# A change to a kernel

A Trainium2 kernel in Tile for eight cores. Each change is traced through the code before it is run; then its result is given, and at the end why.

## The inputs

From the reference program:

~~~python
kernel_name = 'mk_adaln_d1_jaxref_r4_478657'
~~~

The reference program's inputs, by name, type and shape, before any split over the cores:

~~~text
L0_attn_x: bfloat16 [8, 1024, 256]
L0_attn_W_in: bfloat16 [256, 512]
L0_attn_b_in: bfloat16 [512]
L0_attn_conv_w: bfloat16 [256, 1, 4]
L0_attn_conv_b: bfloat16 [256]
L0_attn_W_bc: bfloat16 [256, 32]
L0_attn_b_bc: bfloat16 [32]
L0_attn_W_dt: bfloat16 [256, 256]
L0_attn_b_dt: bfloat16 [256]
L0_attn_A_log: bfloat16 [256, 16]
L0_attn_D: bfloat16 [256]
L0_attn_W_out: bfloat16 [256, 256]
L0_attn_b_out: bfloat16 [256]
L0_attn_ln_g: bfloat16 [256]
L0_attn_ln_b: bfloat16 [256]
L0_ffn_ln_g: bfloat16 [256]
L0_ffn_ln_b: bfloat16 [256]
L0_ffn_aw1: bfloat16 [256, 1024]
L0_ffn_ab1: bfloat16 [1024]
L0_ffn_aw2: bfloat16 [1024, 256]
L0_ffn_ab2: bfloat16 [256]
L0_ffn_gate_w: bfloat16 [256, 6]
L0_ffn_gate_b: bfloat16 [6]
L0_ffn_ew1: bfloat16 [6, 256, 512]
L0_ffn_eb1: bfloat16 [6, 512]
L0_ffn_ew2: bfloat16 [6, 512, 256]
L0_ffn_eb2: bfloat16 [6, 256]
L0_ffn_gens: bfloat16 [4, 256, 256]
L0_ffn_gc_w: bfloat16 [512, 1]
L0_ffn_gc_b: bfloat16 [1]
L0_c: bfloat16 [8, 256]
L0_wmod: bfloat16 [256, 1536]
~~~

## The kernel

This version passes the check below. Parts that the changes do not touch are left out, as marked.

~~~python
import math
import concourse.bass as bass
import concourse.tile as tile
from concourse import masks, mybir
F32 = mybir.dt.float32
FH = mybir.dt.float16
BF = mybir.dt.bfloat16
A = mybir.AluOpType
AF = mybir.ActivationFunctionType
PSUM = bass.MemoryType.PSUM
CHUNKS = [256, 384, 256, 128]
LA = 2
GRP = 4
T = 1024
D = 256
E = 6
NS = 16
NG = 4
NQ = NS // NG
EPS = 1e-5
EXPM_SQ = 2
EXPM_Q = 6
# ... lines 23 to 28 left out
def kernel(tc, ins, outs):
    nc = tc.nc
    out = outs[0]
    I = {k[3:]: v for k, v in ins.items()}
    from contextlib import ExitStack
    with ExitStack() as es:
        const = es.enter_context(tc.tile_pool(name="const", bufs=1))
        work = es.enter_context(tc.tile_pool(name="work", bufs=1))
        ps = es.enter_context(tc.tile_pool(name="ps", bufs=1, space=PSUM))
        def ct(shape, dt, name):
            return const.tile(shape, dt, name=name)
        def row_bc(name, n, parts=128, eng=None):
            t = ct([parts, n], BF, "rb_" + name)
            src = I[name]
            ap = src[:] if len(src.shape) == 1 else src[:, :].rearrange("a b -> (a b)")
            (eng or nc.sync).dma_start(out=t[:], in_=ap[None, :].broadcast_to([parts, n]))
            return t
        def col(name, k, parts=128, eng=None):
            t = ct([parts, k], BF, "c_" + name)
            src = I[name]
            ap = src[:] if len(src.shape) == 1 else src[:, :].rearrange("a b -> (a b)")
            (eng or nc.sync).dma_start(out=t[:], in_=ap.rearrange("(k p) -> p k", p=parts))
            return t
        bounds = []
        t0 = 0
        for c in CHUNKS:
            bounds.append((t0, c))
            t0 += c
        assert t0 == T
        NC = len(CHUNKS)
# ... lines 59 to 102 stand in the diff
        nc.gpsimd.tensor_copy(idb[:], idf[:])
        ones = ct([1, 512], BF, "ones")
        nc.gpsimd.memset(ones[:], 1.0)
        ind5 = ct([5, 516], BF, "ind5")
        nc.gpsimd.memset(ind5[:], 1.0)
        nc.gpsimd.affine_select(
            out=ind5[:], in_=ind5[:], compare_op=A.is_ge, fill=0.0, base=-3, pattern=[[1, 516]], channel_multiplier=1
        )
        n1T = ct([128, 2, 4 + T], BF, "n1T")
        nc.gpsimd.memset(n1T[:, :, 0:4], 0.0)
        hlast = ct([128, 2, NQ, NG], BF, "hlast")
        def mm(shape, dt=F32, name="mm"):
            return ps.tile(shape, dt, name=name, tag="mm", bufs=2)
        def w_(shape, dt, name, bufs=1):
            return work.tile(shape, dt, name=name, tag=name, bufs=bufs)
        def rstd_of(mv, nt, name):
            rs = w_([128, nt], F32, "rs_" + name)
            nc.gpsimd.tensor_tensor(rs[:], mv[:, :, 1], epst[:].broadcast_to([128, nt]), A.add)
            nc.gpsimd.tensor_tensor(rs[:], rs[:], mhalf[:].broadcast_to([128, nt]), A.pow)
            return rs
        def stats(src, nt, name):
            st = w_([128, nt, 6], F32, "st_" + name)
            mv = w_([128, nt, 2], F32, "mv_" + name)
            for j in range(nt):
                nc.vector.bn_stats(st[:, j], src[j])
            for j in range(nt):
                nc.vector.bn_aggr(mv[:, j], st[:, j])
# ... lines 130 to 135 stand in the diff
                nc.tensor.matmul(
                    modc[:, i : i + 1], wmod[:, k, i * 128 : (i + 1) * 128], sc[:, k : k + 1],
                    start=(k == 0), stop=(k == 1),
                )
        mc = ct([128, 4], F32, "mc")
        wk = work.tile([128, 4, 2, D], BF, name="wk", tag="wb", bufs=1)
        bias5 = ct([5, D], BF, "bias5")
        F0 = {}
        def front_ln(ci):
            t0, tn = bounds[ci]
            nt = tn // 128
            j0 = t0 // 128
            mv = stats([xt[:, j0 + j, :] for j in range(nt)], nt, "1")
            F0[ci] = (mv, rstd_of(mv, nt, "1"))
        def front_n1(ci):
            t0, tn = bounds[ci]
            nt = tn // 128
            j0 = t0 // 128
            mv, rs = F0[ci]
            n1 = w_([128, nt, D], BF, "n1")
            for j in range(nt):
                nc.vector.tensor_scalar(
                    n1[:, j], xt[:, j0 + j], mv[:, j, 0:1], rs[:, j : j + 1], A.subtract, A.mult
                )
            pt = mm([128, 2, tn], BF, name="ptr")
            for j in range(nt):
                for k in range(2):
                    nc.tensor.transpose(pt[:, k, j * 128 : (j + 1) * 128], n1[:, j, k * 128 : (k + 1) * 128], idb[:])
            F0[ci] = pt
        def front_h(ci):
            t0, tn = bounds[ci]
            pt = F0[ci]
            for k in range(2):
# ... lines 169 to 189 stand in the diff
            s = S[ci]
            p = mm([32, tn], name="pbc")
            for k in range(2):
                nc.tensor.matmul(p[:], w_bc[:, k], s["xc"][:, k], start=(k == 0), stop=(k == 1))
            bc = w_([32, tn], BF, "bc")
            nc.vector.tensor_scalar(bc[:], p[:], b_bc[:, 0:1], None, A.add)
            bcd = nc.dram_tensor(f"bcd{ci}", [32, tn], BF)
            nc.sync.dma_start(out=bcd[:, :], in_=bc[:])
            s["bcd"] = bcd
        def front_gate(ci):
            t0, tn = bounds[ci]
            s = S[ci]
            sg = ct([128, 2, tn], BF, f"sg{ci}")
            for cti in range(2):
                p = mm([128, tn], name="pgate")
                cs = slice(D + cti * 128, D + (cti + 1) * 128)
                nc.tensor.matmul(p[:], bin5[0:1, cs], ones[:, 0:tn], start=True, stop=False)
                for k in range(2):
# ... lines 208 to 219 stand in the diff
                    nc.tensor.matmul(
# ... lines 221 to 229 stand in the diff
        def bcload(gi):
            ci, nq, cti = U[gi]
            t0, tn = bounds[ci]
            b = w_([128, 2, NG, tn], BF, "BC", 3)
            for q in range(2):
                r0 = q * 16 + nq * NG
                nc.sync.dma_start(
                    out=b[:, q].rearrange("p n t -> p (n t)"),
                    in_=S[ci]["bcd"][r0 : r0 + NG, :]
                    .rearrange("n t -> (n t)")[None, :]
                    .broadcast_to([128, NG * tn]),
                )
            UD[gi]["BC"] = UD[gi + 1]["BC"] = b
        def exps(gi):
            ci, nq, cti = U[gi]
            t0, tn = bounds[ci]
            dA = w_([128, NG, tn + 2], FH, "dA", 2 * GRP)
            nc.vector.memset(dA[:, :, 0:2], 0.0)
            for n in range(NG):
# ... lines 249 to 268 stand in the diff
            h = w_([128, NG, tn + 2], BF, "h", 2)
            d = UD[gi]
            nc.vector.tensor_tensor_scan(
                h[:].rearrange("p n t -> p (n t)"),
                d["dA"][:].rearrange("p n t -> p (n t)"),
                d["uB"][:].rearrange("p n t -> p (n t)"),
                0.0,
                A.mult,
                A.add,
            )
            d["h"] = h
        def carry(gi):
            ci, nq, cti = U[gi]
            if ci + 1 < NC:
                nc.gpsimd.tensor_copy(hlast[:, cti, nq], UD[gi]["h"][:, :, CHUNKS[ci] + 1])
        def gmul(gi):
            d = UD[gi]
            nc.vector.tensor_tensor(d["uB"][:, :, 2:], d["h"][:, :, 2:], d["BC"][:, 1], A.mult)
        def ysum(gi):
            ci, nq, cti = U[gi]
            t0, tn = bounds[ci]
            s = S[ci]
            if nq == 0:
                p = ps.tile([128, tn], F32, name="py", tag="py", bufs=2)
                s.setdefault("py", []).append(p)
                nc.tensor.matmul(p[:], diagd[:, cti], s["xc"][:, cti], start=True, stop=False)
            p = s["py"][cti]
            for n in range(NG):
                nc.tensor.matmul(
                    p[:], idb[:], UD[gi]["uB"][:, n, 2:], start=False, stop=(nq == NQ - 1 and n == NG - 1)
# ... lines 299 to 301 left out
        def late_loads():
# ... lines 303 to 316 left out
            nc.sync.dma_start(out=W["eb1"][:], in_=I["ffn_eb1"][:, :].rearrange("e (k p) -> p (e k)", p=128))
            W["ab2"] = row_bc("ffn_ab2", D, parts=1)
            W["gcr"] = row_bc("ffn_gc_w", 2 * D)
            W["gcb"] = row_bc("ffn_gc_b", 1, parts=1)
            W["eb2"] = ct([E, D], BF, "eb2")
            nc.sync.dma_start(out=W["eb2"][:], in_=I["ffn_eb2"][:, :])
            W["aw2"] = ct([128, 8, D], BF, "aw2")
            nc.sync.dma_start(out=W["aw2"][:], in_=I["ffn_aw2"][:, :].rearrange("(k p) m -> p k m", p=128))
        def late_loads2():
            W["aw1"] = ct([128, 2, 4 * D], BF, "aw1")
            nc.sync.dma_start(out=W["aw1"][:], in_=I["ffn_aw1"][:, :].rearrange("(k p) m -> p k m", p=128))
            W["ew1"] = ct([128, E, 2, 512], BF, "ew1")
            W["ew2"] = ct([128, E, 4, D], BF, "ew2")
            for e in range(E):
                nc.sync.dma_start(
                    out=W["ew1"][:, e], in_=I["ffn_ew1"][e, :, :].rearrange("(k p) m -> p k m", p=128)
                )
        def late_loads3():
            for e in range(E):
                nc.sync.dma_start(
                    out=W["ew2"][:, e], in_=I["ffn_ew2"][e, :, :].rearrange("(k p) m -> p k m", p=128)
                )
        P = {}
        modr = ct([128, 6, D], BF, "modr")
        def prep_mod():
            screp = ct([128, 2, 128], BF, "screp")
            nc.vector.tensor_copy(screp[:], sc[:, :, None].broadcast_to([128, 2, 128]))
            for i in range(1, 3):
                p = mm([128, 512], name="modp")
                for k in range(2):
# ... lines 347 to 353 stand in the diff
            nc.vector.tensor_scalar(sgn[:], row, 0.0, 2.0, A.is_ge, A.mult)
            nc.vector.tensor_scalar(sgn[:], sgn[:], -1.0, None, A.add)
            nc.vector.tensor_tensor(pos[:], row, sgn[:], A.mult)
            nc.vector.tensor_scalar(pos[:], pos[:], 0.25, None, A.max)
            nc.vector.tensor_tensor(pos[:], pos[:], sgn[:], A.mult)
            return pos
        def prep_tail():
            ga = clampsign(modr[:, 2], "ga")
            gb = clampsign(modr[:, 5], "gb")
            gag = ct([128, D], BF, "gag")
            gab = ct([128, D], BF, "gab")
            nc.vector.tensor_tensor(gag[:], ga[:], W["alng"][:], A.mult)
            nc.vector.tensor_tensor(gab[:], ga[:], W["alnb"][:], A.mult)
            cb1 = ct([128, D], BF, "cb1")
            nc.vector.tensor_scalar(cb1[:], modr[:, 4], 1.0, None, A.add)
# ... lines 369 to 371 left out
            P.update(gag=gag, gab=gab, cb1=cb1, gb=gb, fl=fl)
        def prep_z(part):
# ... lines 374 to 378 left out
            for m in range(4 * part, 4 * part + 4):
                nc.vector.tensor_tensor_reduce(
                    junk[:], aw2[:, m], gcr[:, 0:D], 1.0, 0.0, A.mult, A.add, vz[:, m : m + 1]
# ... lines 382 to 387 left out
            nc.vector.tensor_tensor_reduce(junk[0:1, :], W["ab2"][:], gcr[0:1, 0:D], 1.0, 0.0, A.mult, A.add, zb[:])
            zbb = ct([1, 1], BF, "zbb")
            nc.vector.tensor_tensor(zbb[:], zb[:], W["gcb"][:], A.add)
            ab2g = ct([1, D], BF, "ab2g")
            nc.vector.tensor_tensor(ab2g[:], W["ab2"][:], P["gb"][0:1, :], A.mult)
            P.update(vzb=vzb, zbb=zbb, ab2g=ab2g)
        def prep_aw2(half):
            aw2 = W["aw2"]
            hs = slice(half * 2, half * 2 + 2)
            nc.gpsimd.tensor_tensor(aw2[:, hs], aw2[:, hs], P["gb"][:, None, :].broadcast_to([128, 2, D]), A.mult)
        def expm():
            exbuf = work.tile([128, 8, 2, D], F32, name="exbuf", tag="every", bufs=1)
            slots = dict(eB=0, eBT=1, eB2T=2, eX=3, eXT=6, eY0=1, eYT0=7)
            slots.update({f"eX{q}": 4 + q % 2 for q in range(EXPM_Q)})
            def xt_(name):
                return exbuf[:, slots[name]]
            B = xt_("eB")
            BT = xt_("eBT")
            nc.vector.tensor_scalar(B, gens[:], 1.0 / (1 << EXPM_SQ), None, A.mult)
            def transp(dst, src):
                p = mm([128, 2, D], name="ptr32")
                for i in range(2):
                    for k in range(2):
# ... lines 411 to 417 stand in the diff
                    for k in range(2):
                        nc.tensor.matmul(
                            p[:, i], lT[:, k, i * 128 : (i + 1) * 128], r[:, k], start=(k == 0),
                            stop=(k == 1 and diag is None),
                        )
                    if diag is not None:
                        nc.tensor.matmul(
                            p[:, i, i * 128 : (i + 1) * 128], idf[:], diag, start=False, stop=True
                        )
                return p
# ... lines 428 to 442 stand in the diff
            yield
            for q in range(EXPM_Q - 2, -1, -1):
                p = prod(B2T, X, diag=cIs[q])
                X2 = xt_(f"eX{q}")
                nc.vector.scalar_tensor_tensor(X2, B, cf[2 * q + 1], p[:], A.mult, A.add)
                X = X2
                yield
# ... lines 450 to 452 left out
            for sidx in range(EXPM_SQ):
# ... lines 454 to 461 left out
                nc.scalar.copy(Y, prod(XT, X)[:])
                yield
                nc.scalar.copy(YT, prod(X, XT)[:])
                X, XT = Y, YT
                yield
            ev = work.tile([128, 8, 4 * D], BF, name="ev", tag="every", bufs=1)
            mine = send_[:].rearrange("p a b -> p (a b)")
            with tc.collective(replica_groups=[list(range(8))], shared_outs=[ev[:]], sems=1) as cc:
                (recv,) = cc.sems
                inc = cc.remote_dma_broadcast_einops(ev[:], mine, remote_sem=recv, repeat="R p f -> S p R f")
# ... lines 472 to 496 left out
        def ln_steps(ci):
            t0, tn = bounds[ci]
# ... lines 499 to 506 left out
                    nc.vector.tensor_tensor(y2[:, cti], s["py"][cti][:], s["sg"][:, cti], A.mult)
# ... lines 508 to 570 left out
            def l6():
# ... lines 572 to 574 left out
                for k in range(2):
                    nc.vector.tensor_scalar(
                        n4T[:, k], s["pt"][:, k], fl[:, k : k + 1], fl[:, 2 + k : 3 + k], A.mult, A.add
                    )
                s.update(n4T=n4T, base=x1)
            def l7():
                h2, x1 = s["h2"], s["x1"]
                nc.gpsimd.tensor_tensor(h2[:], h2[:], bcx(P["gb"]), A.mult)
                nc.gpsimd.tensor_tensor(x1[:], h2[:], x1[:], A.add)
            return [l0, l1, l2, l3, l4, l5, l6, l7]
        def ffn_fns(ci):
            t0, tn = bounds[ci]
            nt = tn // 128
            s = S[ci]
            def logits():
                n4T = s["n4T"]
                pl = mm([128, nt, 8], name="pl")
                for j in range(nt):
                    nc.tensor.matmul(pl[:, j, 0:E], ones[:, 0:128], W["gate_b"][:], start=True, stop=False)
                    for k in range(2):
                        nc.tensor.matmul(
                            pl[:, j, 0:E], n4T[:, k, j * 128 : (j + 1) * 128], W["gate_w"][:, k], start=False,
                            stop=(k == 1),
                        )
                lg = w_([128, nt, 8], F32, "lg")
                nc.gpsimd.memset(lg[:], -1e30)
                s["pl"], s["lg"] = pl, lg
            def route1():
                lg, pl = s["lg"], s["pl"]
                nc.vector.tensor_copy(lg[:, :, 0:E], pl[:, :, 0:E])
# ... lines 605 to 627 stand in the diff
                for j in range(nt):
                    nc.tensor.transpose(pw[:, j * 128 : (j + 1) * 128], wtk[:, j], idb[:])
                s["pw"] = pw
            def route3():
                wT = w_([E, tn], BF, "wT", 2)
                nc.vector.tensor_copy(wT[:], s["pw"][:])
                wd = nc.dram_tensor(f"wd{ci}", [E, tn], BF)
                nc.sync.dma_start(out=wd[:, :], in_=wT[:])
                wb = w_([128, E, tn], BF, "wb")
                nc.sync.dma_start(
                    out=wb[:].rearrange("p n t -> p (n t)"),
                    in_=wd[:, :].rearrange("n t -> (n t)")[None, :].broadcast_to([128, E * tn]),
                )
                s.update(wT=wT, wb=wb)
            def abel(lo, hi):
                for m in range(lo, hi):
                    if m == 0:
                        s["ha"] = work.tile([128, 8, tn], BF, name="ha", tag="ha", bufs=2)
                    p = ps.tile([128, tn], F32, name="phid", tag="hid", bufs=2)
                    for k in range(2):
                        nc.tensor.matmul(
                            p[:], W["aw1"][:, k, m * 128 : (m + 1) * 128], s["n4T"][:, k], start=(k == 0),
                            stop=(k == 1),
                        )
                    nc.scalar.activation(s["ha"][:, m], p[:], AF.Gelu, bias=W["ab1"][:, m : m + 1])
            def hid(e):
                he = work.tile([128, 4, tn], BF, name="he", tag="he", bufs=3)
                s.setdefault("he", {})[e] = he
                for m in range(4):
                    p = ps.tile([128, tn], F32, name="phid", tag="hid", bufs=2)
                    for k in range(2):
                        nc.tensor.matmul(
                            p[:], W["ew1"][:, e, k, m * 128 : (m + 1) * 128], s["n4T"][:, k], start=(k == 0),
                            stop=(k == 1),
                        )
                    nc.scalar.activation(he[:, m], p[:], AF.Gelu, bias=W["eb1"][:, e * 4 + m : e * 4 + m + 1])
            def wmul(e, eng=None):
                he = s["he"][e]
                (eng or nc.vector).tensor_tensor(
                    he[:], he[:], s["wb"][:, e][:, None, :].broadcast_to([128, 4, tn]), A.mult
                )
            def second(e):
# ... lines 670 to 682 left out
            def fin_m():
                mT = w_([128, 2, tn], BF, "mT")
                for i in range(2):
                    nc.scalar.copy(mT[:, i], s["pm"][i][:])
                s["mT"] = mT
                s["ot"] = w_([128, nt, D], BF, "ot", 2)
                s["tz"] = w_([128, nt, 3], F32, "tz", 2)
                s["pa"] = {}
            def fin_a(j):
                mT = s["mT"]
                ha = s["ha"]
# ... lines 694 to 705 left out
                nc.scalar.activation(tz[:, j, 0:1], pz[:], AF.Tanh, scale=0.5)
                s["pa"][j] = pa
            def fin_b(j):
                tz = s["tz"]
                pa = s["pa"][j]
                nc.vector.tensor_scalar(tz[:, j, 1:2], tz[:, j, 0:1], 0.5, 0.5, A.mult, A.add)
                nc.vector.tensor_scalar(tz[:, j, 2:3], tz[:, j, 0:1], -0.5, 0.5, A.mult, A.add)
                tmp = w_([128, D], BF, "tmp", 2)
                nc.vector.scalar_tensor_tensor(tmp[:], pa[:, 0], tz[:, j, 2:3], s["base"][:, j], A.mult, A.add)
                nc.vector.scalar_tensor_tensor(s["ot"][:, j], pa[:, 1], tz[:, j, 1:2], tmp[:], A.mult, A.add)
            def send():
                every = w_([128, 8, nt * D], BF, "every")
                mine = s["ot"][:].rearrange("p a b -> p (a b)")
                with tc.collective(replica_groups=[list(range(8))], shared_outs=[every[:]], sems=1) as cc:
                    (recv,) = cc.sems
                    inc = cc.remote_dma_broadcast_einops(every[:], mine, remote_sem=recv, repeat="R p f -> S p R f")
                    cc.wait_inc(recv, inc, acquire=[every[:]])
                for r in range(8):
                    nc.sync.dma_start(
                        out=out[r, t0 : t0 + tn, :].rearrange("(j p) d -> p j d", p=128),
                        in_=every[:, r].rearrange("p (j d) -> p j d", j=nt),
                    )
            class Fns:
                pass
            f = Fns()
            f.logits, f.route1, f.route2, f.route3 = logits, route1, route2, route3
# ... lines 732 to 842 stand in the diff
~~~

## The check

Each version is built for the chip and then run in the instruction-level simulator with its race detector on. The run must end, and the outputs must be finite and agree with the reference within bounds. A version can fail by a data race, a semaphore race, a deadlock, NaN or inf, wrong values, a read of memory that it has not written, or a refusal by the build. The simulator fills memory that was never written with NaN and refuses most reads of bytes that still belong to an earlier tile. Tile gives a tile its slot at its first write; tiles of one tag take their slots in the order in which the code first writes them, while other ready work may be reordered; a deadlock over slots is found when the kernel is built. The race detector takes semaphore waits and drains, with what follows from them, as order. Queue order serves between TensorE's matmuls and transposes, except in the row-tile case below; on another engine it does not order a compute instruction's write after an earlier compute instruction's read, whatever the distance. It also counts as data races, when nothing orders them, two engines on one PSUM bank and 32-partition quadrant, reads included; two matmuls from different row tiles of one tiling mode into one bank and quadrant; and two Pool instructions in which different Q7 cores both read or both write the same 16 partitions, the cores being counted from each operand's start partition. A wait on an engine's compute instruction covers its earlier compute instructions. Most reads of SBUF or PSUM bytes last written under another tensor's name are refused, padding included.

## Change 1, to the kernel above

~~~diff
--- before.py
+++ after.py
@@ -59,44 +59,56 @@
         S = [dict() for _ in CHUNKS]
         nt0 = CHUNKS[0] // 128
         sched = es.enter_context(tc.manual_schedule())
-        ccol = ct([128, 2], BF, "ccol")
-        nc.sync.dma_start(out=ccol[:], in_=I["c"][0, :].rearrange("(k p) -> p k", p=128))
         xt = ct([128, 8, D], BF, "xt")
         xr = I["attn_x"][0, :, :].rearrange("(j p) d -> p j d", p=128)
         nc.sync.dma_start(out=xt[:, 0:nt0, :], in_=xr[:, 0:nt0, :])
-        wmod = work.tile([128, 2, 6 * D], BF, name="wmod", tag="ha", bufs=2)
-        wmr = I["wmod"][:, :].rearrange("(k p) m -> p k m", p=128)
-        nc.sync.dma_start(out=wmod[:, :, 0 : 2 * D], in_=wmr[:, :, 0 : 2 * D])
+        ccol = ct([128, 2], BF, "ccol")
+        nc.scalar.dma_start(out=ccol[:], in_=I["c"][0, :].rearrange("(k p) -> p k", p=128))
         w_in = work.tile([128, 2, 2 * D], BF, name="w_in", tag="h2", bufs=1)
-        nc.sync.dma_start(out=w_in[:], in_=I["attn_W_in"][:, :].rearrange("(k p) m -> p k m", p=128))
+        winr = I["attn_W_in"][:, :].rearrange("(k p) m -> p k m", p=128)
+        nc.sync.dma_start(out=w_in[:, :, 0:D], in_=winr[:, :, 0:D])
         cwb = work.tile([128, D, 4], BF, name="cwb", tag="he", bufs=3)
         nc.sync.dma_start(
             out=cwb[:].rearrange("p c k -> p (c k)"),
             in_=I["attn_conv_w"][:, :, :].rearrange("c o k -> (c o k)")[None, :].broadcast_to([128, 4 * D]),
         )
+        wmod = work.tile([128, 2, 6 * D], BF, name="wmod", tag="ha", bufs=2)
+        wmr = I["wmod"][:, :].rearrange("(k p) m -> p k m", p=128)
+        nc.sync.dma_start(out=wmod[:, :, 0 : 2 * D], in_=wmr[:, :, 0 : 2 * D])
+        a_log = ct([128, 2, NS], BF, "a_log")
+        nc.scalar.dma_start(out=a_log[:], in_=I["attn_A_log"][:, :].rearrange("(k p) n -> p k n", p=128))
         cw5 = ct([5, D], BF, "cw5")
         cb5 = ct([5, D], BF, "cb5")
         nc.vector.memset(cw5[:], 0.0)
         nc.vector.memset(cb5[:], 0.0)
         with nc.allow_non_contiguous_dma(reason="tiny transposed conv taps"):
-            nc.sync.dma_start(out=cw5[0:4, :], in_=I["attn_conv_w"][:, :, :].rearrange("c o k -> (o k) c"))
-        nc.sync.dma_start(out=cb5[4:5, :], in_=I["attn_conv_b"][:][None, :])
-        bin5 = row_bc("attn_b_in", 2 * D, parts=5)
+            nc.scalar.dma_start(out=cw5[0:4, :], in_=I["attn_conv_w"][:, :, :].rearrange("c o k -> (o k) c"))
+        nc.scalar.dma_start(out=cb5[4:5, :], in_=I["attn_conv_b"][:][None, :])
+        bin5 = row_bc("attn_b_in", 2 * D, parts=5, eng=nc.scalar)
         w_bc = ct([128, 2, 32], BF, "w_bc")
         nc.sync.dma_start(out=w_bc[:], in_=I["attn_W_bc"][:, :].rearrange("(k p) m -> p k m", p=128))
         b_bc = col("attn_b_bc", 1, parts=32)
         w_dt = ct([128, 2, D], BF, "w_dt")
         nc.sync.dma_start(out=w_dt[:], in_=I["attn_W_dt"][:, :].rearrange("(k p) m -> p k m", p=128))
         b_dt = col("attn_b_dt", 2)
-        a_log = ct([128, 2, NS], BF, "a_log")
-        nc.sync.dma_start(out=a_log[:], in_=I["attn_A_log"][:, :].rearrange("(k p) n -> p k n", p=128))
+        nc.sync.dma_start(out=xt[:, nt0:8, :], in_=xr[:, nt0:8, :])
+        nc.sync.dma_start(out=w_in[:, :, D:], in_=winr[:, :, D:])
         d_col = col("attn_D", 2)
-        nc.sync.dma_start(out=xt[:, nt0:8, :], in_=xr[:, nt0:8, :])
         gens = ct([128, 2, D], BF, "gens")
         epst = ct([128, 1], F32, "epst")
         nc.gpsimd.memset(epst[:], EPS)
         mhalf = ct([128, 1], F32, "mhalf")
         nc.gpsimd.memset(mhalf[:], -0.5)
+        mone = ct([128, 1], F32, "mone")
+        nc.gpsimd.memset(mone[:], -1.0)
+        ebase = ct([128, 1], F32, "ebase")
+        nc.gpsimd.memset(ebase[:], math.e)
+        wz = ct([128, 512], BF, "wz")
+        nc.vector.memset(wz[:], 0.0)
+        def warm(n):
+            p = ps.tile([128, 512], F32, name="warm", tag="moe0", bufs=1)
+            for i in range(n):
+                nc.tensor.matmul(p[:], wz[:, 0:128], wz[:], start=True, stop=True)
         idf = ct([128, 128], F32, "idf")
         masks.make_identity(nc, idf[:])
         idb = ct([128, 128], BF, "idb")
@@ -130,6 +142,11 @@
             return mv
         sc = ct([128, 2], BF, "sc")
         nc.scalar.activation(sc[:], ccol[:], AF.Silu)
+        an = ct([128, 2, NS], F32, "an")
+        nc.scalar.activation(an[:], a_log[:], AF.Exp)
+        sil = ct([128, 1], BF, "sil")
+        nc.scalar.activation(sil[:], sc[:, 0:1], AF.Silu)
+        warm(11)
         modc = mm([128, 4], name="modc")
         for i in range(4):
             for k in range(2):
@@ -169,21 +186,30 @@
                 nc.vector.tensor_scalar(
                     n1T[:, k, 4 + t0 : 4 + t0 + tn], pt[:, k], mc[:, 2 + k : 3 + k], mc[:, k : k + 1], A.mult, A.add
                 )
-        def front_conv(ci):
+        def front_conv_mm(ci, tags=(None, None)):
             t0, tn = bounds[ci]
             s = S[ci]
-            xc = ct([128, 2, tn], BF, f"xc{ci}")
+            s["pc"] = []
             for cti in range(2):
-                p = mm([128, tn], name="pconv")
+                if tags[cti] is None:
+                    p = mm([128, tn], name="pconv")
+                else:
+                    p = ps.tile([128, tn], F32, name="pconv", tag=tags[cti], bufs=2 if tags[cti] == "hid" else 1)
                 cs = slice(cti * 128, (cti + 1) * 128)
                 nc.tensor.matmul(p[:], bias5[:, cs], ind5[:, min(t0, 4) : min(t0, 4) + tn], start=True, stop=False)
-                for tap in range(4):
-                    for k in range(2):
+                for k in range(2):
+                    for tap in range(4):
                         o = 4 + t0 - 3 + tap
                         nc.tensor.matmul(
                             p[:], wk[:, tap, k, cs], n1T[:, k, o : o + tn], start=False, stop=(tap == 3 and k == 1)
                         )
-                nc.scalar.activation(xc[:, cti], p[:], AF.Silu)
+                s["pc"].append(p)
+        def front_silu(ci):
+            t0, tn = bounds[ci]
+            s = S[ci]
+            xc = ct([128, 2, tn], BF, f"xc{ci}")
+            for cti in range(2):
+                nc.scalar.activation(xc[:, cti], s["pc"][cti][:], AF.Silu)
             s["xc"] = xc
         def front_bc(ci):
             t0, tn = bounds[ci]
@@ -208,12 +234,11 @@
                     nc.tensor.matmul(p[:], w_in[:, k, cs], n1T[:, k, 4 + t0 : 4 + t0 + tn], start=False, stop=(k == 1))
                 nc.scalar.activation(sg[:, cti], p[:], AF.Silu)
             s["sg"] = sg
-        def front_dt(ci, ueng):
+        def front_dt(ci):
             t0, tn = bounds[ci]
             s = S[ci]
             xc = s["xc"]
             dt_ = ct([128, 2, tn], F32, f"dt{ci}")
-            u = ct([128, 2, tn], BF, f"u{ci}")
             for cti in range(2):
                 p = mm([128, tn], name="pdt")
                 for k in range(2):
@@ -221,9 +246,14 @@
                         p[:], w_dt[:, k, cti * 128 : (cti + 1) * 128], xc[:, k], start=(k == 0), stop=(k == 1)
                     )
                 nc.scalar.activation(dt_[:, cti], p[:], AF.Softplus, bias=b_dt[:, cti : cti + 1])
+            s["dt"] = dt_
+        def front_u(ci, ueng):
+            t0, tn = bounds[ci]
+            s = S[ci]
+            u = ct([128, 2, tn], BF, f"u{ci}")
             for cti in range(2):
-                ueng.tensor_tensor(u[:, cti], dt_[:, cti], xc[:, cti], A.mult)
-            s.update(dt=dt_, u=u)
+                ueng.tensor_tensor(u[:, cti], s["dt"][:, cti], s["xc"][:, cti], A.mult)
+            s["u"] = u
         U = [(ci, nq, cti) for ci in range(NC) for nq in range(NQ) for cti in range(2)]
         UD = [dict() for _ in U]
         NU = len(U)
@@ -249,20 +279,24 @@
                 nn = nq * NG + n
                 nc.scalar.activation(dA[:, n, 2:], S[ci]["dt"][:, cti], AF.Exp, scale=an[:, cti, nn : nn + 1])
             UD[gi]["dA"] = dA
-        def ubmul(gi, eng):
+        def ubmul(gi, eng, half=None):
             ci, nq, cti = U[gi]
             t0, tn = bounds[ci]
             BC = UD[gi]["BC"]
-            uB = w_([128, NG, tn + 2], BF, "uB", 4)
-            if ci == 0:
-                nc.gpsimd.memset(uB[:, :, 0:2], 0.0)
-            else:
-                nc.gpsimd.memset(uB[:, :, 0:1], 0.0)
-                nc.gpsimd.tensor_copy(uB[:, :, 1], hlast[:, cti, nq])
+            if half in (None, 0):
+                uB = w_([128, NG, tn + 2], BF, "uB", 4)
+                UD[gi]["uB"] = uB
+                if ci == 0:
+                    nc.gpsimd.memset(uB[:, :, 0:2], 0.0)
+                else:
+                    nc.gpsimd.memset(uB[:, :, 0:1], 0.0)
+                    nc.gpsimd.tensor_copy(uB[:, :, 1], hlast[:, cti, nq])
+            uB = UD[gi]["uB"]
+            ns = slice(0, NG) if half is None else slice(half * NG // 2, (half + 1) * NG // 2)
+            nn = NG if half is None else NG // 2
             eng.tensor_tensor(
-                uB[:, :, 2:], BC[:, 0], S[ci]["u"][:, cti][:, None, :].broadcast_to([128, NG, tn]), A.mult
+                uB[:, ns, 2:], BC[:, 0, ns], S[ci]["u"][:, cti][:, None, :].broadcast_to([128, nn, tn]), A.mult
             )
-            UD[gi]["uB"] = uB
         def scan(gi):
             ci, nq, cti = U[gi]
             t0, tn = bounds[ci]
@@ -347,7 +381,7 @@
                     nc.tensor.matmul(
                         p[:], screp[:, k], wmod[:, k, i * 512 : (i + 1) * 512], start=(k == 0), stop=(k == 1)
                     )
-                nc.scalar.copy(modr[:, 2 * i : 2 * i + 2, :].rearrange("p a b -> p (a b)"), p[:])
+                nc.vector.tensor_copy(modr[:, 2 * i : 2 * i + 2, :].rearrange("p a b -> p (a b)"), p[:])
         def clampsign(row, name):
             pos = ct([128, D], BF, name + "_p")
             sgn = w_([128, D], BF, "cl_s")
@@ -411,7 +445,7 @@
                         nc.tensor.transpose(
                             p[:, i, k * 128 : (k + 1) * 128], src[:, k, i * 128 : (i + 1) * 128], idf[:]
                         )
-                nc.scalar.copy(dst, p[:])
+                nc.vector.tensor_copy(dst, p[:])
             def prod(lT, r, diag=None):
                 p = mm([128, 2, D], name="pprod")
                 for i in range(2):
@@ -428,15 +462,16 @@
             transp(BT, B)
             yield
             B2T = xt_("eB2T")
-            nc.scalar.copy(B2T, prod(B, BT)[:])
+            nc.vector.tensor_copy(B2T, prod(B, BT)[:])
             cf = [1.0 / math.factorial(i) for i in range(2 * EXPM_Q)]
             X = xt_("eX")
             cIs = [exbuf[:, 7, i // 2, (i % 2) * 128 : (i % 2) * 128 + 128] for i in range(4)]
             cIs += [exbuf[:, 6, 0, 0:128], exbuf[:, 6, 0, 128:256]]
             top = cIs[5]
-            nc.scalar.mul(top, idf[:], cf[2 * EXPM_Q - 2])
+            cscale = lambda o, c: nc.gpsimd.tensor_scalar(o, idf[:], c, 1.0, A.mult, A.mult)
+            cscale(top, cf[2 * EXPM_Q - 2])
             for q in range(EXPM_Q - 1):
-                nc.scalar.mul(cIs[q], idf[:], cf[2 * q])
+                cscale(cIs[q], cf[2 * q])
             nc.vector.tensor_scalar(X, B, cf[2 * EXPM_Q - 1], None, A.mult)
             for i in range(2):
                 nc.vector.tensor_tensor(X[:, i, i * 128 : (i + 1) * 128], X[:, i, i * 128 : (i + 1) * 128], top, A.add)
@@ -605,23 +640,27 @@
                 mx = w_([128, nt, 8], F32, "mx")
                 for j in range(nt):
                     nc.vector.max(mx[:, j], lg[:, j])
-                df = w_([128, nt], F32, "df")
-                nc.vector.tensor_tensor(df[:], mx[:, :, 0], mx[:, :, 1], A.subtract)
-                th = w_([128, nt], F32, "th")
-                nc.scalar.activation(th[:], df[:], AF.Tanh, scale=0.5)
+                df = w_([128, nt, 4], F32, "df")
+                ex_, e1, p1, th = (df[:, :, i] for i in range(4))
+                bc1 = lambda c: c[:].broadcast_to([128, nt])
+                g = nc.gpsimd
+                g.tensor_tensor(e1, mx[:, :, 1], mx[:, :, 0], A.subtract)
+                g.tensor_tensor(ex_, bc1(ebase), e1, A.pow)
+                g.tensor_tensor(e1, ex_, bc1(mone), A.subtract)
+                g.tensor_tensor(p1, e1, bc1(mone), A.pow)
+                g.tensor_tensor(ex_, ex_, p1, A.mult)
+                g.tensor_tensor(th, p1, ex_, A.subtract)
                 w1 = w_([128, nt, E], F32, "w1")
                 w2 = w_([128, nt, E], F32, "w2")
                 b3 = lambda a: a[:, :, None].broadcast_to([128, nt, E])
                 nc.vector.tensor_tensor(w1[:], lg[:, :, 0:E], b3(mx[:, :, 0]), A.is_ge)
                 nc.vector.tensor_tensor(w2[:], lg[:, :, 0:E], b3(mx[:, :, 1]), A.is_ge)
-                s.update(th=th, w1=w1, w2=w2)
+                s.update(df=df, w1=w1, w2=w2)
             def route2():
-                th, w1, w2 = s["th"], s["w1"], s["w2"]
+                w1, w2 = s["w1"], s["w2"]
                 b3 = lambda a: a[:, :, None].broadcast_to([128, nt, E])
-                s2 = w_([128, nt], F32, "s2")
-                nc.vector.tensor_scalar(s2[:], th[:], -0.5, 0.5, A.mult, A.add)
-                nc.vector.tensor_tensor(w1[:], w1[:], b3(th), A.mult)
-                nc.vector.tensor_tensor(w2[:], w2[:], b3(s2), A.mult)
+                nc.vector.tensor_tensor(w1[:], w1[:], b3(s["df"][:, :, 3]), A.mult)
+                nc.vector.tensor_tensor(w2[:], w2[:], b3(s["df"][:, :, 0]), A.mult)
                 wtk = w_([128, nt, E], BF, "wtk")
                 nc.vector.tensor_tensor(wtk[:], w1[:], w2[:], A.add)
                 pw = mm([E, tn], BF, name="pw")
@@ -732,111 +771,178 @@
             f.abel, f.hid, f.wmul, f.second = abel, hid, wmul, second
             f.fin_m, f.fin_a, f.fin_b, f.send, f.nt = fin_m, fin_a, fin_b, send, nt
             return f
-        an = ct([128, 2, NS], F32, "an")
         diagd = ct([128, 2, 128], BF, "diagd")
-        front_ln(0)
-        for k in range(2):
-            nc.vector.tensor_tensor(
+        def wkmul(k, eng):
+            eng.tensor_tensor(
                 wk[:, :, k],
                 w_in[:, k, 0:D][:, None, :].broadcast_to([128, 4, D]),
                 cwb[:].rearrange("p c k -> p k c"),
                 A.mult,
             )
-            if k == 0:
-                front_n1(0)
+        front_ln(0)
+        wkmul(0, nc.vector)
+        wkmul(1, nc.gpsimd)
+        front_n1(0)
+        nc.vector.tensor_copy(mc[:, 0:2], modc[:, 0:2])
+        nc.vector.tensor_scalar(mc[:, 2:4], modc[:, 2:4], 1.0, None, A.add)
+        warm(2)
+        front_h(0)
         nc.vector.tensor_tensor(bias5[:], bin5[:, 0:D], cw5[:], A.mult)
         nc.vector.tensor_tensor(bias5[:], bias5[:], cb5[:], A.add)
-        nc.vector.tensor_copy(mc[:, 0:2], modc[:, 0:2])
-        nc.vector.tensor_scalar(mc[:, 2:4], modc[:, 2:4], 1.0, None, A.add)
-        front_h(0)
-        front_conv(0)
+        front_conv_mm(0)
+        front_silu(0)
+        nc.vector.tensor_scalar(an[:], an[:], -1.0, None, A.mult)
+        for c in range(1, NC):
+            front_ln(c)
         front_bc(0)
         bcload(0)
         bcload(2)
-        front_gate(0)
-        for k in range(2):
-            nc.gpsimd.tensor_tensor(diagd[:, k], idb[:], d_col[:, k : k + 1].broadcast_to([128, 128]), A.mult)
-        front_dt(0, nc.vector)
+        front_dt(0)
         late_loads()
-        nc.scalar.activation(an[:], a_log[:], AF.Exp)
-        nc.vector.tensor_scalar(an[:], an[:], -1.0, None, A.mult)
-        for gi in range(GRP):
+        front_n1(1)
+        front_u(0, nc.vector)
+        front_h(1)
+        front_conv_mm(1)
+        front_n1(2)
+        front_h(2)
+        front_conv_mm(2, ("hid", "hid"))
+        for gi in range(2 * GRP):
             exps(gi)
-        front_ln(1)
-        front_n1(1)
         ubmul(0, nc.vector)
         ubmul(1, nc.gpsimd)
         BG = {}
-        def at(slot, half, *fns):
-            BG.setdefault((slot, half), []).extend(fns)
-        at(0, 0, lambda: front_h(1), lambda: front_conv(1), late_loads2)
-        at(0, 1, lambda: front_ln(2))
-        at(1, 0, lambda: front_n1(2), lambda: front_bc(1))
-        at(1, 1, lambda: front_h(2), lambda: front_conv(2), lambda: front_ln(3))
-        at(2, 0, lambda: front_n1(3), lambda: front_bc(2))
-        at(2, 1, lambda: front_h(3), lambda: front_conv(3), lambda: front_bc(3))
-        at(2, 1, lambda: [front_gate(c) for c in range(1, NC)])
-        at(3, 0, lambda: [front_dt(c, nc.gpsimd if c > 1 else nc.vector) for c in range(1, NC)], late_loads3)
-        at(4, 0, prep_mod)
-        at(4, 1, prep_tail)
-        at(5, 0, lambda: prep_z(0))
-        at(5, 1, lambda: prep_z(1))
+        def at(slot, pos, *fns):
+            BG.setdefault((slot, pos), []).extend(fns)
+        at(0, 1, lambda: front_n1(3))
+        at(0, 2, lambda: front_h(3), lambda: front_conv_mm(3, ("moe0", "moe1")), late_loads2)
+        for k in range(2):
+            at(0, 2, lambda k=k: nc.gpsimd.tensor_tensor(
+                diagd[:, k], idb[:], d_col[:, k : k + 1].broadcast_to([128, 128]), A.mult))
+        at(1, 2, prep_mod)
+        at(2, 2, prep_tail)
+        at(3, 1, lambda: [front_silu(c) for c in range(1, NC)], late_loads3)
+        at(4, 1, lambda: front_bc(1), lambda: [front_gate(c) for c in range(2)])
+        at(4, 2, lambda: [front_gate(c) for c in range(2, NC)])
+        at(5, 1, lambda: [front_dt(c) for c in range(1, NC)])
+        at(5, 2, lambda: [front_bc(c) for c in range(2, NC)])
+        at(5, 2, lambda: front_u(1, nc.gpsimd))
+        at(6, 1, lambda: prep_z(0))
+        at(7, 1, lambda: prep_z(1))
+        at(7, 2, lambda: front_u(2, nc.gpsimd), lambda: front_u(3, nc.gpsimd))
         for i in range(4):
-            at(5 + i, 1, lambda i=i: prep_aw2(i))
+            at(9 + i, 2, lambda i=i: prep_aw2(i))
         ex = expm()
-        for i in range(24):
-            at(3 + i, 1, lambda: next(ex, None))
+        for slot in (1, 2, 3, 6, 7, 7, 8, 8, 10, 10, 11, 11, 12, 13, 13, 13, 14, 14, 15, 15, 15):
+            at(slot, 2, lambda: next(ex, None))
         FN = [ffn_fns(ci) for ci in range(NC)]
-        for ci in range(NC):
+        LS = [ln_steps(ci) for ci in range(NC)]
+        def lane(ci):
             b = 8 * (ci + 1)
             f = FN[ci]
-            L = ln_steps(ci)
-            at(b, 0, L[0], L[1])
+            L = LS[ci]
+            q = lambda fn, *a: (lambda: fn(*a))
+            at(b, 1, L[0], L[1])
             at(b + 1, 0, L[2])
-            at(b + 2, 0, L[3])
-            at(b + 3, 0, L[4])
-            at(b + 4, 0, L[5])
-            at(b + 4, 1, L[6], f.logits, L[7])
-            at(b + 5, 0, f.route1)
-            at(b + 5, 1, f.route2)
-            at(b + 6, 0, f.route3)
-            at(b + 6, 0, lambda f=f: f.abel(0, 4))
-            at(b + 6, 1, lambda f=f: f.abel(4, 8))
-            at(b + 7, 0, lambda f=f: f.hid(0))
-            at(b + 7, 1, lambda f=f: f.hid(1))
-            b += 8
-            at(b, 0, lambda f=f: (f.wmul(0), f.second(0)))
-            at(b, 1, lambda f=f: (f.wmul(1), f.second(1)))
-            at(b + 2, 0, lambda f=f: f.hid(2))
-            at(b + 2, 1, lambda f=f: f.hid(3))
-            at(b + 3, 0, lambda f=f: (f.wmul(2), f.hid(4)))
-            at(b + 3, 1, lambda f=f: (f.second(2), f.wmul(3), f.hid(5)))
-            at(b + 4, 0, lambda f=f: (f.wmul(4)))
-            at(b + 4, 1, lambda f=f: (f.second(3), f.wmul(5, nc.gpsimd)))
-            at(b + 5, 0, lambda f=f: (f.second(4)))
-            at(b + 5, 1, lambda f=f: (f.second(5), f.fin_m()))
-            for j in range(f.nt):
-                at(b + 6 + j // 2, j % 2, lambda f=f, j=j: f.fin_a(j))
-                at(b + 6 + (j + 1) // 2, (j + 1) % 2, lambda f=f, j=j: f.fin_b(j))
-            at(b + 8, 0, lambda f=f: f.send())
+            at(b + 1, 1, L[3])
+            at(b + 2, 0, L[4])
+            at(b + 2, 1, L[5])
+            at(b + 3, 0, L[6], f.logits)
+            at(b + 3, 1, f.route1, q(f.abel, 0, 4))
+            at(b + 3, 2, q(f.abel, 4, 8), L[7])
+            at(b + 4, 0, f.route2)
+            at(b + 4, 1, f.route3)
+            if ci + 2 < NC:
+                at(b + 6, 1, q(f.hid, 0))
+                at(b + 6, 2, q(f.hid, 1))
+                at(b + 7, 0, q(f.wmul, 0), q(f.second, 0), q(f.hid, 2))
+                at(b + 7, 1, q(f.wmul, 1), q(f.second, 1), q(f.hid, 3))
+                at(b + 8, 0, q(f.wmul, 2), q(f.second, 2))
+                at(b + 9, 0, q(f.wmul, 3), q(f.second, 3))
+                at(b + 10, 1, q(f.hid, 4))
+                at(b + 10, 2, q(f.hid, 5))
+                at(b + 11, 1, q(f.wmul, 4), q(f.second, 4))
+                at(b + 12, 0, q(f.wmul, 5), q(f.second, 5), f.fin_m)
+                pos = [(b + 12 + i // 3, i % 3) for i in range(1, 9)]
+                for j in range(f.nt):
+                    at(*pos[j], q(f.fin_a, j))
+                    at(*pos[j + 1], q(f.fin_b, j))
+                at(b + 15, 2, f.send)
+            else:
+                at(b + 4, 2, q(f.hid, 0))
+                at(b + 5, 1, q(f.hid, 1))
+                at(b + 6, 1, q(f.hid, 2))
+                at(b + 7, 0, q(f.wmul, 0), q(f.second, 0))
+        for ci in range(NC - 1):
+            lane(ci)
+        expsched = {6: range(8, 12)}
+        for gi in range(8, NU, 4):
+            expsched[gi] = range(gi + 4, min(gi + 8, NU))
+        def run(gi, pos):
+            for f in BG.pop((gi, pos), []):
+                f()
         for gi in range(NU):
-            if gi % GRP == 0:
-                for k in range(gi + GRP, min(gi + 2 * GRP, NU)):
-                    exps(k)
+            for k in expsched.get(gi, ()):
+                exps(k)
             if gi > 0:
                 carry(gi - 1)
                 ysum(gi - 1)
+            if gi + LA < NU:
+                ubmul(gi + LA, nc.gpsimd, 0)
+            run(gi, 0)
+            if gi + LA < NU:
+                ubmul(gi + LA, nc.gpsimd, 1)
+            scan(gi)
+            run(gi, 1)
             if gi + 4 < NU and gi % 2 == 0:
                 bcload(gi + 4)
-            if gi + LA < NU:
-                ubmul(gi + LA, nc.gpsimd)
-            scan(gi)
-            for f in BG.pop((gi, 0), []):
-                f()
             gmul(gi)
-            for f in BG.pop((gi, 1), []):
-                f()
+            run(gi, 2)
+        for key in sorted(BG):
+            run(*key)
+        f, L, p = FN[NC - 1], LS[NC - 1], FN[NC - 2]
         ysum(NU - 1)
-        for key in sorted(BG):
-            for f in BG[key]:
-                f()
+        L[0]()
+        L[1]()
+        p.wmul(1)
+        p.second(1)
+        p.hid(3)
+        L[2]()
+        p.wmul(2)
+        p.second(2)
+        p.hid(4)
+        L[3]()
+        p.wmul(3)
+        p.second(3)
+        p.hid(5)
+        L[4]()
+        p.wmul(4)
+        p.second(4)
+        L[5]()
+        p.wmul(5)
+        p.second(5)
+        p.fin_m()
+        L[6]()
+        f.logits()
+        f.abel(0, 4)
+        f.route1()
+        p.fin_a(0)
+        f.route2()
+        f.abel(4, 8)
+        p.fin_b(0)
+        f.route3()
+        L[7]()
+        for j in range(1, p.nt):
+            p.fin_a(j)
+            p.fin_b(j)
+        p.send()
+        for e in range(E):
+            f.hid(e)
+            f.wmul(e)
+            if e:
+                f.second(e - 1)
+        f.second(E - 1)
+        f.fin_m()
+        for j in range(f.nt):
+            f.fin_a(j)
+            f.fin_b(j)
+        f.send()
~~~

### Trace

1. Hunks in order.
   - Loads: reordered, some moved to `nc.scalar`. `w_in` and `xt` arrive in two parts. New `mone`, `ebase`, `wz`. `warm` takes PSUM tag `moe0`.
   - `an` is computed early; a dummy Silu and `warm(11)` are added.
   - `front_conv` is split into `front_conv_mm` (tags `mm`, `hid`, or `moe0`/`moe1`) and `front_silu`; the tap and k loops are swapped.
   - `front_dt` is split from `front_u`. `ubmul` works in halves.
   - `prep_mod` and two expm copies move from ScalarE to VectorE. The `cIs` scaling moves to GpSimd.
   - `route1`/`route2`: tanh is replaced by pow arithmetic in `df` [128, nt, 4].
   - Main schedule: `front_ln(1..3)` is issued together, `front_n1(1)`, `front_n1(2)` and the convolutions come before the loop, Silus at slot 3, new lanes and a new tail.

2. Loads. Does any read precede its bytes? `w_in[:, :, 0:D]` feeds `wkmul`; `w_in[:, :, D:]` feeds `front_gate`, first at (4, 1). `a_log` is loaded before the Exp, and `an` is negated on VectorE before `exps(0)`. The halves are written under the same tile names. These close.

3. `warm`: `wz` is memset before use, and [128, 512] F32 is 2 KiB, one bank. Tags mm 2, py 2, hid 2, moe0 1 and moe1 1 make 8 banks, if the omitted lines use no other tag. The result is never read, and matmul order covers the repeated writes.

4. Convolution flags. The new order is k outer, tap inner, so the last matmul is k=1, tap=3, which is where `stop=(tap == 3 and k == 1)` holds. The bias matmul keeps `start=True`. One group per bank, so no other group's bits are cleared.

5. Routing arithmetic. With d = mx0 − mx1: `ex_` = e^(−d), `e1` = ex + 1 (subtracting −1), `p1` = 1/(1+ex) = σ, `ex_` becomes 1−σ, `th` = 2σ−1 = tanh(d/2). Index 3 is `th` and index 0 is 1−σ, the old `s2`. The base is above 0 and the exponents are finite. GpSimd touches only SBUF here. Values agree.

6. `ubmul` halves: half 0 allocates `uB` and writes columns 0:2 and rows 0:2; half 1 writes rows 2:4. Both precede the scan of that unit by two slots. `carry(gi - 1)` comes first, and `hlast` for unit gi+2 was written by the unit eight earlier (gi−6). Closed.

7. PSUM reads moved to VectorE are legal. `cscale` reads `idf` and writes `exbuf`, both SBUF, so GpSimd is legal there.

8. LayerNorm buffers. `w_` defaults to `bufs=1`. `stats(..., nt, "1")` uses tags `st_1` and `mv_1`; `rstd_of` uses `rs_1`. The new code runs:
   `for c in range(1, NC): front_ln(c)`
   before `front_n1(1)`. What frees `mv_1` for c=2?
   - c=0: `mv` is read by `front_n1(0)`, already issued. Free.
   - c=1: `bn_aggr(mv[:, j], ...)` takes the only slot. Its last readers are `front_n1(1)`'s `tensor_scalar` instructions with `mv[:, j, 0:1]`.
   - c=2: `bn_aggr` is the first write of the next `mv_1` tile, so it needs that slot back. `front_n1(1)` is a VectorE instruction written later, after `front_bc(0)`, `front_dt(0)` and `late_loads()`.
   - c=3: the same, against `front_n1(2)`.

   On VectorE in written order, `bn_aggr` for c=2 waits for `front_n1(1)`, which stands behind it on the same engine. The Trainium skill says the VectorE queue is strict FIFO. `rs_1` has one slot too: the Pool add for c=2 needs the readers of `rs` for c=1 finished, and those are the same VectorE instructions.

9. Does anything let `front_n1(1)` go first? The kernel enters `tc.manual_schedule()`, whose evident purpose is to take the written order. If the builder still let ready work pass, `front_n1(1)` could precede the blocked `bn_aggr`, as its inputs are ready. The printed code does not show that context's rule. The old order alternated `front_ln(1)`, `front_n1(1)`, `front_ln(2)`, `front_n1(2)`, `front_ln(3)`, each normalisation written before the next statistics; the one buffer was then sufficient.

10. The `mm` tag, two slots. `front_conv_mm(1)` has tags `(None, None)`, so both `pconv` tiles sit in `mm` until `front_silu(1)` at (3, 1). Before that, `front_n1(2)` allocates `ptr` from `mm`, then `front_n1(3)`, `prep_mod` and the first expm steps do so too.
    - Trip c=2: `ptr` waits for the release of the first `pconv` of c=1, whose reader is a ScalarE Silu.
    - ScalarE holds `exps(0..7)` before it: 8 tiles of `dA`, with `2 * GRP` = 8 slots.
    - `exps` also issues `nc.vector.memset(dA[:, :, 0:2], 0.0)`, the first write of each `dA` in the code, behind `front_h(2)` on VectorE.

    `front_h(2)` needs `ptr`. If the Exp must follow its tile's first write, the circle closes: memset, `front_h(2)`, `ptr`, Silu, Exp. The memset and Exp columns are disjoint, so this circle is weaker than step 8's. In a single global written order it also stops, since the Silu stands after `ptr`.

11. `hid` and `moe` tags: `pconv` c=2 holds both `hid` slots and c=3 holds `moe0`/`moe1` until (3, 1). The first `phid` comes at slot 11 and the first `second` at slot 15. These close.

12. Lanes. `he` (3 slots): lane 0 issues hid(0), hid(1), second(0), hid(2), second(1), hid(3), so at most two are live; lane 2 reaches three before `second(0)` at (31, 0). `wb`: lane 1 writes at (20, 1), after lane 0's wmul(5) at (20, 0). `ha`: lane 2 at slot 27 takes the slot lane 0 left at slot 21. Pending `pm` tiles do not overlap: fin_m at 20 and 28, next `second(0)` at 23 and 31. These close.

13. The expm generator gets 21 `next` calls. The old code made 21 before `send(0)` at (24, 0), which takes the same one-slot tag `every`. The remaining yields lie in omitted lines, so only that agreement can be set down.

14. Weighing. Arithmetic, operands and lane order hold. The first fault met is `mv_1`: one buffer, three successive `front_ln` calls, with the releasing reads later on the same VectorE. The second is `mm` held across `front_n1(2)`. Both are waits over slots, found at the build. The doubt is whether the builder moves ready VectorE work past the blocked write; under the written order the cycle is certain. A deadlock is the forecast.

Verdict before the run: it deadlocks (chance of passing: 22 in 100).

### Result

The version deadlocked.

~~~text
concourse.bass_interp.DeadlockException: Deadlock detected!
Tile mv_1_259 (needed by I-262, InstBNStatsAggregate from kernel.py::141) is waiting for a slot of tag 'mv_1' (without tag= or offset=, a tile's tag is its name) of pool 'work' (bufs=1); all of that tag's slots are held by mv_1_248.
If the tiles on a line above must be live at the same time, raise bufs= for their tag or give some of them another tag.
Core 0, ins I-263, InstBNStatsAggregate from kernel.py::141 deadlocked waiting for instruction I-262, InstBNStatsAggregate from kernel.py::141 to start in instruction I-263
Core 0, ins I-265, InstTensorTensor from kernel.py::132 deadlocked waiting for instruction I-263, InstBNStatsAggregate from kernel.py::141 to complete in instruction I-265
Core 0, ins I-265, InstTensorTensor from kernel.py::132 deadlocked waiting for instruction I-262, InstBNStatsAggregate from kernel.py::141 to complete in instruction I-265
Core 0, ins I-266, InstTensorTensor from kernel.py::133 deadlocked waiting for instruction I-265, InstTensorTensor from kernel.py::132 to complete in instruction I-266
Core 0, ins I-269, InstBNStats from kernel.py::139 deadlocked waiting for instruction I-263, InstBNStatsAggregate from kernel.py::141 to start in instruction I-269
Core 0, ins I-270, InstBNStatsAggregate from kernel.py::141 deadlocked waiting for instruction I-269, InstBNStats from kernel.py::139 to complete in instruction I-270
Core 0, ins I-270, InstBNStatsAggregate from kernel.py::141 deadlocked waiting for instruction I-262, InstBNStatsAggregate from kernel.py::141 to start in instruction I-270
Core 0, ins I-272, InstTensorTensor from kernel.py::132 deadlocked waiting for instruction I-265, InstTensorTensor from kernel.py::132 to start in instruction I-272
Core 0, ins I-272, InstTensorTensor from concourse/kernel
~~~

## Trying a fix

Step 8 found this fault: mv_1_259, wanted by I-262, is the next statistics tile while mv_1_248 holds the only slot for front_n1(1). `rs_1` gets the same cure. Step 10's `mm` fault also stands, so here chunk 1 is to pass its Silus before front_n1(2). The message is cut.

~~~diff
--- before.py
+++ after.py
@@ -163,6 +163,6 @@
             nt = tn // 128
             j0 = t0 // 128
-            mv = stats([xt[:, j0 + j, :] for j in range(nt)], nt, "1")
-            F0[ci] = (mv, rstd_of(mv, nt, "1"))
+            mv = stats([xt[:, j0 + j, :] for j in range(nt)], nt, f"f{ci}")
+            F0[ci] = (mv, rstd_of(mv, nt, f"f{ci}"))
         def front_n1(ci):
             t0, tn = bounds[ci]
@@ -804,4 +804,5 @@
         front_h(1)
         front_conv_mm(1)
+        front_silu(1)
         front_n1(2)
         front_h(2)
@@ -821,5 +822,5 @@
         at(1, 2, prep_mod)
         at(2, 2, prep_tail)
-        at(3, 1, lambda: [front_silu(c) for c in range(1, NC)], late_loads3)
+        at(3, 1, lambda: [front_silu(c) for c in range(2, NC)], late_loads3)
         at(4, 1, lambda: front_bc(1), lambda: [front_gate(c) for c in range(2)])
         at(4, 2, lambda: [front_gate(c) for c in range(2, NC)])
~~~

Each chunk now owns its statistics and rstd tiles, so no `front_ln` waits for a later normalisation. Chunk 1's `pconv` tiles are read before `front_n1(2)` asks for `mm`; chunks 2 and 3 still batch their Silus at slot 3. The added tiles take a few hundred bytes per partition. The remaining risks are a slot or ordering fault in the new lanes or in left-out lines, and the total of SBUF. A pass is more likely than not. Chance of passing: 72 in 100.

The patched version passed the check.

The run bears out step 8: with a statistics and rstd tile per chunk the build finishes, and the version passes the check; it was not run on a chip. The patch cures the fault for the check. It also gives `st_` a tag per chunk, which the message did not ask for, and takes chunk 1's Silus out of the batch at slot 3. The `front_silu(1)` edit was not tested alone, so step 10's deadlock stays unproven.

## Why change 1 failed

With `bufs=1` the first write of the next tile waits for the last reader of the tile before it. If that reader itself stands behind the waiting write, neither can go. `w_` gives that default to `mv_1` and `rs_1`, and under `tc.manual_schedule()` the build did not let the later VectorE reader pass. The change writes `front_ln(1)` to `front_ln(3)` in a row, so the first `bn_aggr` of chunk 2 waits for `front_n1(1)`, which stands behind it on VectorE. Before the change `front_ln` and `front_n1` alternated, so each tile was read before the next was written.

On a chip. The build stops while the instructions are being ordered, so no program exists and nothing reaches a chip.

The trace in hindsight. Step 8 decided it. Step 9 left open whether ready work might pass the blocked write; the result settles that it did not.

Step 10's second fault, `mm` held across `front_n1(2)`, was not reached by the failing run. The patched version does not have it there, because `front_silu(1)` now reads both tiles before `front_n1(2)`; no run shows that deadlock alone.

Step 6 holds. Step 1 says too much in placing the convolutions before the loop: chunk 3's `front_conv_mm` is at (0, 2), inside it. Step 12 is wrong in one number: lane 0 leaves `ha` at slot 20, not 21, since its last `fin_a` is placed at (20, 2) and the printed `fin_b` does not read `ha`; its conclusion stands. Steps 3, 12 and 13 rested in part on left-out lines.

To carry over. When calls that each allocate from a one-slot tag are batched ahead of their consumers under a fixed written order, check that no tile's last reader stands behind the next tile's first write, in its engine's order or through a chain of waits. Writing every last reader before that write is the plain way to be sure.
